# A change to a kernel

A Trainium2 kernel in raw Bass. Each change is traced through the code before it is run; then its result is given, and at the end why.

## The inputs

The reference program's inputs, by name, type and shape:

~~~text
x: float32 [32, 128, 128]
cond_1024: float32 [32, 128]
ctx_1024: float32 [32, 77, 128]
L0_xcond_W_mod: float32 [128, 768]
L0_xcond_b_mod: float32 [768]
L0_xcond_W_qkv: float32 [128, 384]
L0_xcond_b_qkv: float32 [384]
L0_xcond_W_proj: float32 [128, 128]
L0_xcond_b_proj: float32 [128]
L0_xcond_W_qc: float32 [128, 128]
L0_xcond_b_qc: float32 [128]
L0_xcond_W_kvc: float32 [128, 256]
L0_xcond_b_kvc: float32 [256]
L0_xcond_W_cproj: float32 [128, 128]
L0_xcond_b_cproj: float32 [128]
L0_xcond_W_mlp1: float32 [128, 512]
L0_xcond_b_mlp1: float32 [512]
L0_xcond_W_mlp2: float32 [512, 128]
L0_xcond_b_mlp2: float32 [128]
~~~

## The kernel

This version passes the check below. Parts that the changes do not touch are left out, as marked.

~~~python
from contextlib import ExitStack
import concourse.bass as bass
from concourse import mybir
B, T, C = 32, 128, 128
H, D = 16, 8
S = 77
F = 512
G = 2
NPAIR = B // G
GT, GS = G * T, G * S
NF = F // 128
MG = 4
NGRP = B // MG
# ... lines 14 to 19 stand in the diff
HALF = 64
KROWS = 62
ROWSTEP = 8
NM = H // 2
# ... lines 24 to 39 left out
MISC = [("max_c1", "back3", 0), ("proj_c", "back4", 1),
# ... lines 41 to 52 left out
        self.par = k % 2
# ... lines 54 to 56 left out
    def first(self, m=1):
        return isinstance(self.n, int) and self.n < m
# ... lines 59 to 72 left out
    def last(self, n=0):
# ... lines 74 to 77 left out
        at = next(n for n, (name, _, unit) in enumerate(uses) if (name, unit) == (stream, u))
# ... lines 79 to 89 left out
        slot, at = self, names.index(name)
# ... lines 91 to 99 left out
LOOP = (2, (NPAIR - 2) // 2)
# ... lines 101 to 110 left out
def block_kernel(nc, x, cond, ctx, w_mod, b_mod, w_qkv, b_qkv, w_proj, b_proj, w_qc, b_qc, w_kvc, b_kvc,
# ... lines 112 to 115 left out
    with es:
        def sb(name, shape, dt=f32):
            return es.enter_context(nc.sbuf_tensor(name, shape, dt))
        def pairbuf(name, shape, dt=f32):
            return [sb(f"{name}{i}", shape, dt) for i in range(2)]
        sems = {}
# ... lines 122 to 124 left out
        xs = sb("xs", [T, B, C])
        ctx_sb = sb("ctx_sb", [S, B, C])
        cond_sb = sb("cond_sb", [B, C])
        wmod_sb = sb("wmod_sb", [C, 6 * C])
        wqkv_sb = sb("wqkv_sb", [C, 3 * C])
        wproj_sb = sb("wproj_sb", [C, C])
        wqc_sb = sb("wqc_sb", [C, C])
        wkvc_sb = sb("wkvc_sb", [C, 2 * C])
        wcproj_sb = sb("wcproj_sb", [C, C])
        w1_sb = sb("w1_sb", [C, F])
        w2_sb = sb("w2_sb", [128, NF, C])
        wdh = sb("wdh", [C, 4, C])
        bmod_sb = sb("bmod_sb", [C, 6])
        bdh = sb("bdh", [C, 4])
        bv_sb = sb("bv_sb", [C, 2])
        bo_sb = sb("bo_sb", [C, 3])
        b1_sb = sb("b1_sb", [128, NF])
        bo2 = sb("bo2", [C, 2])
        ident = sb("ident", [128, 128])
        ident16 = sb("ident16", [128, 128], bf16)
        condT = sb("condT", [C, B])
# ... lines 146 to 152 stand in the diff
        qk_st = pairbuf("qk_st", [128, NM, 2, GT], bf16)
        qkc_st = pairbuf("qkc_st", [128, NM, 2, GT], bf16)
        v_m = pairbuf("v_m", [T, G, H, 32])
        vc_m = pairbuf("vc_m", [T, G, H, 32])
        ln = {}
        for kind, rows in (("x", T), ("ctx", S), ("x1", T)):
# ... lines 159 to 165 left out
        qkcp = sb("qkcp", [C, 2, 3, GT], bf16)
# ... lines 167 to 180 left out
        for kind in ("s", "c"):
            att[kind] = dict(sum=sb(f"{kind}_sum", [128, G, 2, T]),
                             rden=sb(f"{kind}_rden", [T, 2 * G, 8]),
                             o=sb(f"{kind}_o", [T, 2 * G, 8, D]))
# ... lines 185 to 195 stand in the diff
        m_ve = sb("m_ve", [T, MG])
# ... lines 197 to 203 left out
        wide = [es.enter_context(nc.psum_tensor(f"wide{i}", [128, 2, 512], f32)) for i in range(2)]
        ps_max, ps_st = wide
        ps_o = es.enter_context(nc.psum_tensor("ps_o", [128, 512], f32))
# ... lines 207 to 220 stand in the diff
                     "m_stats_set m_mv_set m_ve_set m_rstd_set m_n_set m_nt_ps m_nT_set m_h_ps m_hT_set m_y_ps "
# ... lines 222 to 228 left out
        def w(eng, name, value):
            eng.wait_ge(sems[name], value)
# ... lines 231 to 244 left out
        def batches(p):
            return bass.ds(2 * p.n, G) if not isinstance(p.n, int) else slice(2 * p.n, 2 * p.n + G)
        def column(tile, p, b):
            return tile[:, batch(p, b)]
# ... lines 249 to 251 left out
        u32 = mybir.dt.uint32
        block = es.enter_context(nc.Block())
        @block.sync
# ... lines 255 to 291 stand in the diff
                        sp.dma_start(dst[c:128:ROWSTEP], parts[:].rearrange("c a p t -> c (a p) t")[:, a:b + 4:b + 3 - a]
# ... lines 293 to 297 left out
            def slot(s):
# ... lines 299 to 330 left out
                if a:
                    w(sp, "qk1_set", a.n + 1)
                    stack(qk_st[a.par], qkp, f"qk_in{a.par}", 1)
                    w(sp, "qk2_set", a.n + 1)
                    stack(qk_st[a.par], qkp, f"qk_in{a.par}", 2)
                if f:
# ... lines 337 to 348 stand in the diff
                    sp.dma_start(w1_sb[:], w_mlp1).then_inc(sems["w12_in"], 16)
                    sp.dma_start(w2_sb[:], w_mlp2.rearrange("(k f) c -> f k c", k=NF)).then_inc(sems["w12_in"], 16)
            slots(sp, slot, between)
            def store(g, par):
                w(sp, "m_out_set", g + 1)
                src = m_out[par][:]
                at = bass.ds(g, 1) if not isinstance(g, int) else slice(g, g + 1)
                dst = out.rearrange("(g b) t c -> g t b c", b=MG)[at].rearrange("o t b c -> t (o b) c")
                sp.dma_start(dst, src).then_inc(sems[f"out{par}"], 16)
# ... lines 358 to 363 left out
        def _(pool):
            nc.gpsimd.memset(ident[:], 0.0).then_inc(sems["z_pool"], 1)
            pool.wait_ge(sems["z_pool"], 1)
            nc.gpsimd.affine_select(out=ident[:], in_=ident[:], compare_op=ALU.not_equal, fill=1.0, base=0,
                                    pattern=[[-1, 128]], channel_multiplier=1).then_inc(sems["z_pool"], 1)
            pool.wait_ge(sems["z_pool"], 2)
            nc.gpsimd.tensor_copy(ident16[:], ident[:]).then_inc(sems["id_set"], 1)
# ... lines 371 to 376 stand in the diff
                nc.gpsimd.tensor_tensor(L["ve"][:], L["mv"][:, :, 1], eps_sb[0:L["rows"], 0:G],
                                        ALU.add).then_inc(sems[f"{kind}_ve_set"], 1)
# ... lines 379 to 383 left out
            def halves(p, rest, dst, name):
                nc.gpsimd.tensor_copy(dst[1], rest).then_inc(sems[f"{name}1_set"], 1)
                w(pool, f"{name}1_set", p.n + 1)
                nc.gpsimd.tensor_tensor(dst[2], rest, dst[1], ALU.subtract).then_inc(sems[f"{name}2_set"], 1)
            def parts(p, whole, dst, rest, ready, name, loaded):
# ... lines 389 to 395 left out
                w(pool, f"{name}h_set", p.n + 1)
# ... lines 397 to 409 stand in the diff
                hold(pool, counted, NU * p.n + 2 * b + 2)
                nc.gpsimd.tensor_copy(nmt[:, b, 0], mxt[:, b]).then_inc(sems[high], 1)
                w(pool, high, 2 * p.n + b + 1)
                nc.gpsimd.tensor_tensor(nmt[:, b, 1], mxt[:, b], nmt[:, b, 0], ALU.subtract).then_inc(sems[both], 1)
            def m_rstd_step(g):
                w(pool, "m_mv_set", g + 1)
                nc.gpsimd.tensor_tensor(m_ve[:], m_mv[:, :, 1], eps_sb[:, 0:MG], ALU.add).then_inc(sems["m_ve_set"], 1)
                w(pool, "m_ve_set", g + 1)
# ... lines 418 to 435 stand in the diff
                    parts(f, qcx[:], [qkcp[:, 0, n] for n in range(3)], qcr[:], "qc0_set", "qc", "qkc_in")
                if s.last(2):
                    m_rstd_step(0)
# ... lines 439 to 447 stand in the diff
                    split_max(h, 1, mx, nm, "mx_set", "nmh_set", "nm_set", "mts_ps")
                if a:
                    if not a.first():
                        q = a.shift(-1)
# ... lines 452 to 463 stand in the diff
                    rstd("x", far)
                if d:
                    parts(d, kcx[:].rearrange("c (b k) -> c b k", b=G), key_parts,
# ... lines 467 to 496 stand in the diff
        @block.vector
# ... lines 498 to 535 stand in the diff
                    last = nc.vector.bn_stats(L["stats"][:, b], src(b))
# ... lines 537 to 543 left out
            def normalise(kind, p, src, taken):
# ... lines 545 to 548 left out
                for b in range(G):
# ... lines 550 to 560 stand in the diff
            def ctx_of(p):
                return lambda b: ctx_sb[:, batch(p, b)].rearrange("t o c -> t (o c)")
            def maxima(p, u, ready, mxt, keys, done, split):
# ... lines 564 to 568 left out
                nc.vector.reduce_max(mxt[:, b].rearrange("q (x r) -> q r x", r=2)[:, r], src, AX.X,
                                     negate=True).then_inc(sems[done], 1)
            def attention_out(p, kind, job, ready, rden_name, name, taken):
                src = ps_misc[BANK[job]][:].rearrange("q (r m x) -> q r m x", r=2 * G, x=2 * D)
                w(dve, ready, p.n + 1)
                nc.vector.reciprocal(att[kind]["rden"][:], src[:, :, :, D]).then_inc(sems[rden_name], 1)
# ... lines 575 to 577 left out
                nc.vector.tensor_tensor(att[kind]["o"][:], src[:, :, :, 0:D],
                                        att[kind]["rden"][:].unsqueeze(3).to_broadcast([T, 2 * G, 8, D]),
                                        ALU.mult).then_inc(sems[name], 1)
            def rest(psum, bias, part, dst):
                return nc.vector.scalar_tensor_tensor(dst, psum, bias, part, ALU.add, ALU.subtract)
            def residual(p, ready, job, name):
                w(dve, ready, p.n + 1)
# ... lines 585 to 600 stand in the diff
                at = bass.ds(MG * g + b, 1) if not isinstance(g, int) else slice(MG * g + b, MG * g + b + 1)
                return xs[:, at].rearrange("t o c -> t (o c)")
# ... lines 603 to 619 left out
            def m_residual(g, par, first=False):
# ... lines 621 to 623 left out
                nc.vector.tensor_tensor(m_out[par][:], xs[:, group(g)],
                                        ps_yt[:, :].rearrange("t (b c) -> t b c", b=MG), ALU.add).then_inc(sems["m_out_set"], 1)
            def slot(s):
                far, a, h, d, f, e, z = (s.pair(n) for n in ("far", "ahead", "here", "back1", "back2", "back3", "back4"))
                for t in range(BEATS):
                    if t == 3 and s.last(2):
                        dve.wait_ge(sems["x2_set"], NPAIR - 3)
# ... lines 631 to 634 left out
                        residual(z, "projc_ps", "proj_c", "x2_set")
# ... lines 636 to 642 stand in the diff
                        aggregate("x1", d)
# ... lines 644 to 653 left out
                    if t == 4 and a:
# ... lines 655 to 657 left out
                        rest(ps_misc[BANK["qk"]][:, 0:GT], bdh[:, 0:1], qkp[:, 0, 0], qkr[:, 0])
                        rest(ps_misc[BANK["qk"]][:, GT:2 * GT], bdh[:, 1:2], qkp[:, 1, 0],
                             qkr[:, 1]).then_inc(sems["qkr_set"], 1)
# ... lines 661 to 685 stand in the diff
            m_residual(0, 0, True)
# ... lines 687 to 693 left out
            m_residual(NGRP - 2, 0)
# ... lines 695 to 702 stand in the diff
                    w(act, pv, NU * p.n + u - 1)
                nc.scalar.activation(dst[u % 2][:].rearrange("k x q -> k (x q)"), ps_st[:].rearrange("k s x -> k (s x)"),
# ... lines 705 to 736 left out
                    act.wait_ge(sems["b1_in"], 16)
# ... lines 738 to 741 left out
            def m_gate(g, par, first=False):
                w(act, "m_y_ps", g + 1)
                for b in range(MG):
                    last = nc.scalar.activation(m_y[par][:, b * T:(b + 1) * T], ps_y[:, b * T:(b + 1) * T], ACT.Identity,
                                                bias=one(gb_m, g, b), scale=one(mod[:, 5], g, b))
                last.then_inc(sems["m_y_set"], 1)
            def spread(n, src):
                w(act, "gbc_ps", n + 1)
                nc.scalar.activation(gate_bc[:, 4 * n:4 * n + 4].rearrange("p b c -> p (b c)"), src,
                                     ACT.Copy).then_inc(sems["gbc_set"], 1)
            def slot(s):
                a, h, d, f, e, z = (s.pair(n) for n in ("ahead", "here", "back1", "back2", "back3", "back4"))
                for t in range(BEATS):
                    if t == 6 and s.last(2):
                        m_modulate(0, 0, True)
                    if t == 3 and s.last(1):
# ... lines 758 to 767 stand in the diff
                        w(act, "qc_ps", f.n + 1)
                        if f.first():
                            act.wait_ge(sems["bc_in"], 16 * 4)
                        else:
                            w(act, "qcr_set", f.n)
                        nc.scalar.activation(qcx[:], ps_misc[BANK["q_c"]][:, 0:GT], ACT.Identity,
                                             bias=bdh[:, 2:3]).then_inc(sems["qc0_set"], 1)
# ... lines 775 to 781 left out
                            act.wait_ge(sems["mod_set"], 1)
# ... lines 783 to 798 left out
                            act.wait_ge(sems["bd_in"], 16 * 4)
# ... lines 800 to 811 left out
                            act.wait_ge(sems["zvc_set"], 1)
                            act.wait_ge(sems["bc_in"], 16 * 4)
# ... lines 814 to 819 left out
                    if t == 7 and d:
                        w(act, "x1t_ps", d.n + 1)
                        nc.scalar.activation(x1T[:], ps_misc[BANK["x1_t"]][:, 0:GT], ACT.Copy).then_inc(sems["x1T_set"], 1)
# ... lines 823 to 828 left out
                    if use:
# ... lines 830 to 835 stand in the diff
                            act.wait_ge(sems["zv_set"], 1)
                        if not a.first(2):
                            w(act, "pv_ps", NU * (a.n - 1))
                        values(v_m[a.par], T, ps_misc[BANK["v"]][:, 0:G * C]).then_inc(sems["v_set"], 1)
# ... lines 840 to 862 left out
        def _(pe):
            mm, tr = nc.tensor.matmul, nc.tensor.transpose
            pe.wait_ge(sems["id_set"], 1)
            pe.wait_ge(sems["wm_in"], 16 * 2)
            tr(ps_max[:, 0, 0:B], cond_sb[:], ident[0:B, 0:B]).then_inc(sems["cond_t"], 1)
# ... lines 868 to 874 stand in the diff
                    job, p = before
# ... lines 876 to 878 left out
            def scores(p, u, st, keys, counted):
                b, r = divmod(u, 2)
                for j in range(4):
                    for s_ in range(2):
                        lo, m = HALF * s_, 2 * j + r
# ... lines 884 to 887 left out
            def scores_t(p, u, st, counted):
                b, r = divmod(u, 2)
                for j in range(4):
                    for s_ in range(2):
                        lo, m = HALF * s_, 2 * j + r
# ... lines 893 to 896 left out
            def values(p, u, probs, vt, counted):
                b, r = divmod(u, 2)
                at = u * T
                for s_ in range(2):
                    for j in range(4):
                        last = mm(ps_o[32 * j:32 * j + 32, at:at + T], vt[p.par][:, b, 4 * j + 2 * r + s_],
# ... lines 903 to 915 stand in the diff
                before = s.use_before(uses, stream, u)
# ... lines 917 to 929 left out
                    pe.wait_ge(sems["w12_in"], 16 * 2)
# ... lines 931 to 949 left out
            def slot(s):
# ... lines 951 to 979 left out
                for t in range(BEATS):
# ... lines 981 to 988 left out
                    if use:
# ... lines 990 to 993 left out
                        scores(p, u, qkc_st, S, "smaxc_ps")
                    use = s.unit(self_exp(t))
                    if use:
# ... lines 997 to 1003 stand in the diff
# ... lines 1004 to 1033 left out
                    if s.last(1):
                        if t in (0, 1):
                            pe.wait_ge(sems["mxc_set"], NU * NPAIR)
# ... lines 1037 to 1039 left out
                        if t in (5, 6):
                            pe.wait_ge(sems["expc_set"], NU * NPAIR)
# ... lines 1042 to 1044 left out
                    if t == 0 and e:
                        max_t("max_c1", e, 1, nmc, "nmc_set", "mtc_ps")
                    if t == 0 and z:
# ... lines 1048 to 1054 stand in the diff
                                last = mm(dst[i:i + 32, b * C:(b + 1) * C], ocT[:, b * T + i:b * T + i + 32], wcproj_sb[:],
# ... lines 1056 to 1063 stand in the diff
                    if t == 2 and h:
                        max_t("max_s0", h, 0, nm, "nm_set", "mts_ps")
                    if t == 2 and d:
                        flip_sums("o_t", "s", d, "sum_set", "ot_ps")
                    def rows_v():
                        dst = bank(s, "v")
                        for b in range(G):
                            last = mm(dst[:, b * C:(b + 1) * C], xmT[:, b * T:(b + 1) * T], wqkv_sb[:, 2 * C:3 * C],
                                      start=True, stop=True)
                        last.then_inc(sems["v_ps"], 1)
# ... lines 1074 to 1080 stand in the diff
                        w(pe, "xmT_set", a.n + 1)
# ... lines 1082 to 1094 left out
                    if t == 4 and d:
                        dst = bank(s, "proj")
                        w(pe, "oT_set", d.n + 1)
# ... lines 1098 to 1109 stand in the diff
                            for i in range(0, S, 32):
                                n = min(32, S - i)
# ... lines 1112 to 1120 left out
                    if t == 7 and e:
# ... lines 1122 to 1143 stand in the diff
            pe.wait_ge(sems["sumc_set"], NPAIR)
            m_down(0, 0, True)
            m_up(1, 1, chunks=range(2, NF))
            pe.wait_ge(sems["x2_set"], NPAIR)
# ... lines 1148 to 1181 left out
~~~

## The check

Each version is built for the chip and then run in the instruction-level simulator with its race detector on. The run must end, and the outputs must be finite and agree with the reference within bounds. A version can fail by a data race, a semaphore race, a deadlock, NaN or inf, wrong values, a read of memory that it has not written, or a refusal by the build. The simulator fills memory that was never written with NaN and refuses most reads of bytes that still belong to an earlier tile.

## Change 1, to the kernel above

~~~diff
--- before.py
+++ after.py
@@ -14,6 +14,8 @@
 NU = 4
 BEATS = 2 * NU
 EPS = 1e-6
+NG = 2 * B + 1
+PIECES = [0, G, B // 4, B // 2, 3 * B // 4, B]
 SCALE = float(D) ** -0.5
 COMBOS = [(0, 0), (0, 1), (1, 0), (1, 1), (0, 2), (2, 0)]
 NCMB = len(COMBOS)
@@ -146,7 +148,6 @@
         tanh_c = sb("tanh_c", [C, B])
         siluT = sb("siluT", [C, B])
         mod = sb("mod", [C, 6, B])
-        bo_bc = sb("bo_bc", [128, C])
         gb_m = sb("gb_m", [C, B])
         eps_sb = sb("eps_sb", [128, MG])
         mhalf = sb("mhalf", [128, MG])
@@ -185,11 +186,12 @@
         oT = sb("oT", [C, GT])
         ocT = sb("ocT", [C, GT])
         gate_bc = sb("gate_bc", [128, B, C])
-        gb_bc = sb("gb_bc", [128, B, C])
+        gsrc = sb("gsrc", [C, NG])
+        gres = sb("gres", [C, NG])
+        g3 = sb("g3", [C, 3, NG], bf16)
+        g_rows = sb("g_rows", [128, 3, C], bf16)
+        sel = sb("sel", [128, B], bf16)
         wg = sb("wg", [C, G, C])
-        bc3 = sb("bc3", [C, 3], bf16)
-        bcr = sb("bcr", [C, 1])
-        bc_rows = sb("bc_rows", [128, C], bf16)
         ones = sb("ones", [128, T], bf16)
         m_stats = sb("m_stats", [T, MG, 6])
         m_mv = sb("m_mv", [T, MG, 2])
@@ -207,14 +209,14 @@
         ps_misc = [es.enter_context(nc.psum_tensor(f"ps_misc{i}", [128, 512], f32)) for i in range(3)]
         ps_nt, ps_y, ps_yt = ps_misc[2], ps_o, ps_misc[0]
         ps_h = [wide[k // 2][:, k % 2] for k in range(4)]
-        for name in ("w_in wm_in wq_in bm_in bd_in b_in bc_in b1_in w12_in x_in0 x_in1 x_in2 x_in3 c_in0 c_in1 c_in2 c_in3 z_pool z_dve zq_set zk_set zv_set zvc_set "
-                     "pad_set id_set wdh_set cond_t condT_set "
-                     "tanh_set sig_set silu_set mod_ps mod_set bo_ps bo_set gb_set bc1_set bcr_set bc2_set bc3_set bc_ps bc_set "
+        for name in ("w_in wm_in wq_in bm_in bd_in b_in bc_in b1_in w12_in wc_in x_in0 x_in1 x_in2 x_in3 x_in4 c_in0 c_in1 c_in2 c_in3 c_in4 z_pool z_dve zq_set zk_set zv_set zvc_set "
+                     "pad_set id_set wdh_set wdc_set cond_t condT_set "
+                     "tanh_set sig_set silu_set mod_ps mod_set bo_ps bo_set gb_set gsrc_set g1_set gr_set g2_set g3_set g_ps g_set sel_set "
                      "xt_ps qk_ps v_ps ctxt_ps kvc_ps proj_ps x1t_ps qc_ps projc_ps mts_ps mtc_ps "
                      "smax_ps smaxc_ps st_ps stc_ps pv_ps pvc_ps ot_ps obt_ps oct_ps obct_ps "
                      "xmT_set qk0_set v_set cT_set kvc0_set x1T_set qc0_set exp_set expc_set "
                      "sum_set sumc_set oT_set ocT_set "
-                     "qch_set kch_set gbt_set gbc_ps gbc_set wg_set xb_set qkr_set kcr_set qcr_set mx_set mxc_set nmh_set nm_set nmch_set nmc_set nmT_set "
+                     "qch_set kch_set gbc_ps gbc_set wg_set qkr_set kcr_set qcr_set mx_set mxc_set nmh_set nm_set nmch_set nmc_set nmT_set "
                      "nmcT_set rden_set o_set rdenc_set oc_set x1_set x2_set "
                      "qk1_set qk2_set kc1_set kc2_set qc1_set qc2_set "
                      "qk_in0 qk_in1 qkc_in0 qkc_in1 m_in00 m_in01 m_in10 m_in11 mc_in00 mc_in01 mc_in10 mc_in11 "
@@ -255,37 +257,22 @@
         def _(sp):
             def o_rows(src):
                 return src.rearrange("(j r m) c -> r j m c", r=2, m=2 * D)
-            def halves(n, src, at, name):
-                for s_ in range(2):
-                    sp.dma_start(bdh[HALF * s_:HALF * (s_ + 1), n:n + 1],
-                                 src[at:at + C].rearrange("(m s d o) -> s d m o", s=2, d=D, o=1)[s_]
-                                 ).then_inc(sems[name], 16)
-            q4 = B // 4
-            def load(n):
-                sp.dma_start(xs[:, n * q4:(n + 1) * q4],
-                             x[n * q4:(n + 1) * q4].rearrange("b t c -> t b c")).then_inc(sems[f"x_in{n}"], 16)
-                sp.dma_start(ctx_sb[:, n * q4:(n + 1) * q4],
-                             ctx[n * q4:(n + 1) * q4].rearrange("b t c -> t b c")).then_inc(sems[f"c_in{n}"], 16)
+            def load_x(n):
+                lo, hi = PIECES[n:n + 2]
+                sp.dma_start(xs[:, lo:hi], x[lo:hi].rearrange("b t c -> t b c")).then_inc(sems[f"x_in{n}"], 16)
+            def load_c(n):
+                lo, hi = PIECES[n:n + 2]
+                sp.dma_start(ctx_sb[:, lo:hi], ctx[lo:hi].rearrange("b t c -> t b c")).then_inc(sems[f"c_in{n}"], 16)
             sp.dma_start(cond_sb[:], cond).then_inc(sems["wm_in"], 16)
             sp.dma_start(wmod_sb[:], w_mod).then_inc(sems["wm_in"], 16)
-            load(0)
+            load_x(0)
             sp.dma_start(wqkv_sb[:], w_qkv).then_inc(sems["wq_in"], 16)
-            with nc.allow_non_contiguous_dma(reason="bias columns"):
-                sp.dma_start(bmod_sb[:], b_mod.rearrange("(k c) -> c k", k=6)).then_inc(sems["bm_in"], 16)
-                halves(0, b_qkv, 0, "bd_in")
-                halves(1, b_qkv, C, "bd_in")
+            load_x(1)
+            for r in range(2):
+                sp.dma_start(wcproj_sb[r * C // 2:(r + 1) * C // 2], o_rows(w_cproj)[r]).then_inc(sems["w_in"], 16)
             for dst, src in ((wqc_sb, w_qc), (wkvc_sb, w_kvc)):
-                sp.dma_start(dst[:], src).then_inc(sems["wq_in"], 16)
-            for dst, src in ((wproj_sb, w_proj), (wcproj_sb, w_cproj)):
-                for r in range(2):
-                    sp.dma_start(dst[r * C // 2:(r + 1) * C // 2], o_rows(src)[r]).then_inc(sems["w_in"], 16)
-            with nc.allow_non_contiguous_dma(reason="bias columns"):
-                for n, (src, at) in enumerate(((b_qkv, 2 * C), (b_kvc, C))):
-                    for r in range(2):
-                        sp.dma_start(bv_sb[r * C // 2:(r + 1) * C // 2, n:n + 1],
-                                     o_rows(src[at:at + C].rearrange("(c o) -> c o", o=1))[r]).then_inc(sems["b_in"], 16)
-                for n, src in enumerate((b_proj, b_cproj, b_mlp2)):
-                    sp.dma_start(bo_sb[:, n:n + 1], src.rearrange("(c o) -> c o", o=1)).then_inc(sems["b_in"], 16)
+                sp.dma_start(dst[:], src).then_inc(sems["wc_in"], 16)
+            load_c(0)
             def stack(dst, parts, name, last):
                 for c, (a, b) in enumerate(COMBOS):
                     if max(a, b) == last:
@@ -337,12 +324,16 @@
                     w(sp, "nmcT_set", 2 * f.n + 1)
                     max_rows(qkc_st[f.par], 0, nmcT, f"mc_in{f.par}0")
             def between(s):
-                if -1 <= s <= 1:
-                    load(s + 2)
                 if s == -1:
-                    with nc.allow_non_contiguous_dma(reason="bias columns"):
-                        halves(2, b_qc, 0, "bc_in")
-                        halves(3, b_kvc, 0, "bc_in")
+                    load_c(1)
+                    load_x(2)
+                if s == 0:
+                    load_x(3)
+                    load_c(2)
+                if s == 1:
+                    load_x(4)
+                    load_c(3)
+                    load_c(4)
                 if s == 1:
                     with nc.allow_non_contiguous_dma(reason="bias columns"):
                         sp.dma_start(b1_sb[:], b_mlp1.rearrange("(k c) -> c k", k=NF)).then_inc(sems["b1_in"], 16)
@@ -371,6 +362,20 @@
             nc.gpsimd.memset(eps_sb[:], EPS).then_inc(sems["z_pool"], 1)
             nc.gpsimd.memset(mhalf[:], -0.5).then_inc(sems["z_pool"], 1)
             pool.wait_ge(sems["z_pool"], 4)
+            for par in range(2):
+                nc.gpsimd.memset(qk_st[par][:, :, 1].bitcast(u32), 0x3F803F80).then_inc(sems["zk_set"], 1)
+            nc.gpsimd.tensor_tensor(sel[:], ident16[:, 0:B], ident16[:, B:2 * B], ALU.add).then_inc(sems["sel_set"], 1)
+            for vt in vc_m:
+                nc.gpsimd.memset(vt[:], 0.0).then_inc(sems["z_pool"], 1)
+            pool.wait_ge(sems["sel_set"], 1)
+            nc.gpsimd.tensor_tensor(sel[:], sel[:], ident16[:, 2 * B:3 * B], ALU.add).then_inc(sems["sel_set"], 1)
+            nc.gpsimd.memset(g_rows[:], 0.0).then_inc(sems["sel_set"], 1)
+            pool.wait_ge(sems["z_pool"], 6)
+            for vt in vc_m:
+                for s_ in range(2):
+                    last = nc.gpsimd.memset(vt[0:S].rearrange("t b (m s) n -> t (b m) s n", s=2)[
+                        :, :, s_, 2 * D * s_ + D:2 * D * s_ + D + 1], 1.0)
+            last.then_inc(sems["zvc_set"], 1)
             def rstd(kind, p):
                 L = ln[kind]
                 w(pool, f"{kind}_mv_set", p.n + 1)
@@ -397,13 +402,6 @@
                 nc.gpsimd.tensor_tensor(rest, whole, dst[0], ALU.subtract).then_inc(sems[f"{name}r_set"], 1)
                 hold(pool, f"{name}r_set", p.n + 1)
                 halves(p, rest, dst, name)
-            def bias_rows(n):
-                if n == 0:
-                    w(pool, "bc_set", 1)
-                if n % 2 == 0:
-                    w(pool, "gbc_set", n // 2 + 1)
-                nc.gpsimd.tensor_tensor(gb_bc[:, 2 * n:2 * n + 2], gate_bc[:, 2 * n:2 * n + 2],
-                                        bo_bc[:].unsqueeze(1).to_broadcast([128, G, C]), ALU.mult).then_inc(sems["gbt_set"], 1)
             def split_max(p, b, mxt, nmt, counted, high, both, taken):
                 if not p.first():
                     w(pool, taken, 2 * p.n + b - 1)
@@ -418,18 +416,11 @@
                 nc.gpsimd.tensor_tensor(m_rstd[:], m_ve[:], mhalf[:, 0:MG], ALU.pow).then_inc(sems["m_rstd_set"], 1)
             def gated(p):
                 if p.first():
-                    w(pool, "gbc_set", 1)
+                    w(pool, "gbc_set", 2 * NF)
                 else:
                     w(pool, "proj_ps", p.n)
-                    if isinstance(p.n, int) and p.n == 1:
-                        w(pool, "gbc_set", 8)
                 nc.gpsimd.tensor_tensor(wg[:], wproj_sb[:].unsqueeze(1).to_broadcast([C, G, C]), gate_bc[:, batches(p)],
                                         ALU.mult).then_inc(sems["wg_set"], 1)
-                w(pool, "x_n_set", p.n + 1)
-                if isinstance(p.n, int):
-                    w(pool, "gbt_set", min(p.n + 1, NPAIR))
-                nc.gpsimd.tensor_tensor(xs[:, batches(p)], xs[:, batches(p)], gb_bc[:, batches(p)],
-                                        ALU.add).then_inc(sems["xb_set"], 1)
             def slot(s):
                 far, a, h, d, f = (s.pair(n) for n in ("far", "ahead", "here", "back1", "back2"))
                 if f:
@@ -439,9 +430,6 @@
                 if h:
                     split_max(h, 0, mx, nm, "mx_set", "nmh_set", "nm_set", "mts_ps")
                     rstd("ctx", h)
-                early = isinstance(s.i, int) and 1 <= 2 * s.i + s.k <= 3
-                if early:
-                    bias_rows(4 * (2 * s.i + s.k))
                 if d:
                     gated(d)
                 if h:
@@ -452,12 +440,8 @@
                         w(pool, f"qk_in{q.par}", 16 * NCMB * (q.turn + 1))
                     hold(pool, "qkr_set", a.n + 1)
                     halves(a, qkr[:], [qkp[:, :, n] for n in range(3)], "qk")
-                if early:
-                    bias_rows(4 * (2 * s.i + s.k) + 1)
                 if d:
                     rstd("x1", d)
-                if early:
-                    bias_rows(4 * (2 * s.i + s.k) + 2)
                 if f:
                     split_max(f, 0, mxc, nmc, "mxc_set", "nmch_set", "nmc_set", "mtc_ps")
                 if far:
@@ -467,30 +451,21 @@
                           kcr[:].rearrange("c (b k) -> c b k", b=G), "kvc0_set", "kc", "qkc_in")
                 if f:
                     split_max(f, 1, mxc, nmc, "mxc_set", "nmch_set", "nmc_set", "mtc_ps")
-                if early:
-                    bias_rows(4 * (2 * s.i + s.k) + 3)
-                if h and h.first():
-                    for n in range(4):
-                        bias_rows(n)
-                if isinstance(s.i, int) and 2 * s.i + s.k == 3:
-                    w(pool, "gbt_set", NPAIR)
-                if far:
-                    if far.first():
-                        pool.wait_ge(sems["wq_in"], 16 * 3)
-                        for n, (src, at) in enumerate(((wqkv_sb, 0), (wqkv_sb, C), (wqc_sb, 0), (wkvc_sb, 0))):
-                            for s_ in range(2):
-                                last = nc.gpsimd.tensor_copy(
-                                    wdh[:, n, HALF * s_:HALF * (s_ + 1)].rearrange("c (d m) -> c d m", d=D),
-                                    src[:, at:at + C].rearrange("c (m s d) -> c s d m", s=2, d=D)[:, s_])
-                            last.then_inc(sems["wdh_set"], 1)
-                        for par in range(2):
-                            nc.gpsimd.memset(qk_st[par][:, :, 1].bitcast(u32), 0x3F803F80).then_inc(sems["zk_set"], 1)
-                        for par in range(2):
-                            nc.gpsimd.memset(qkc_st[par][:, :, 1].bitcast(u32), 0).then_inc(sems["z_pool"], 1)
-                        pool.wait_ge(sems["z_pool"], 6)
-                        for par in range(2):
-                            nc.gpsimd.memset(qkc_st[par][:, :, 1].rearrange("c m (b k) -> c m b k", b=G)[:, :, :, 0:S],
-                                             1.0).then_inc(sems["zk_set"], 1)
+                if a and a.first():
+                    pool.wait_ge(sems["wc_in"], 16 * 2)
+                    for n, src in ((2, wqc_sb), (3, wkvc_sb)):
+                        for s_ in range(2):
+                            last = nc.gpsimd.tensor_copy(
+                                wdh[:, n, HALF * s_:HALF * (s_ + 1)].rearrange("c (d m) -> c d m", d=D),
+                                src[:, 0:C].rearrange("c (m s d) -> c s d m", s=2, d=D)[:, s_])
+                        last.then_inc(sems["wdc_set"], 1)
+                    for par in range(2):
+                        nc.gpsimd.memset(qkc_st[par][:, :, 1].bitcast(u32), 0).then_inc(sems["z_pool"], 1)
+                    nc.gpsimd.memset(qkcp[:].bitcast(u32), 0).then_inc(sems["pad_set"], 1)
+                    pool.wait_ge(sems["z_pool"], 8)
+                    for par in range(2):
+                        nc.gpsimd.memset(qkc_st[par][:, :, 1].rearrange("c m (b k) -> c m b k", b=G)[:, :, :, 0:S],
+                                         1.0).then_inc(sems["zk_set"], 1)
             slots(pool, slot)
             with pool.Fori(1, NGRP) as g:
                 m_rstd_step(g)
@@ -498,38 +473,59 @@
         def _(dve):
             for st in qk_st:
                 nc.vector.memset(st[:, :, 0].bitcast(u32), 0).then_inc(sems["zq_set"], 1)
+            for vt in v_m:
+                nc.vector.memset(vt[:], 0.0).then_inc(sems["z_dve"], 1)
             dve.wait_ge(sems["cond_t"], 1)
             nc.vector.tensor_copy(condT[:], ps_max[:, 0, 0:B]).then_inc(sems["condT_set"], 1)
             dve.wait_ge(sems["tanh_set"], 1)
             nc.vector.tensor_scalar(tanh_c[:], tanh_c[:], 0.5, 0.5, ALU.mult, ALU.add).then_inc(sems["sig_set"], 1)
             dve.wait_ge(sems["sig_set"], 1)
             nc.vector.tensor_tensor(siluT[:], tanh_c[:], condT[:], ALU.mult).then_inc(sems["silu_set"], 1)
-            def tables():
-                dve.wait_ge(sems["mod_ps"], 1)
+            def tables(ks, n):
+                dve.wait_ge(sems["mod_ps"], n)
                 dve.wait_ge(sems["bm_in"], 16)
-                for k in range(6):
+                for k in ks:
                     last = nc.vector.tensor_scalar(mod[:, k], ps_max[:, 0, k * B:(k + 1) * B], bmod_sb[:, k:k + 1],
                                                    1.0 if k in (1, 4) else 0.0, ALU.add, ALU.add)
                 last.then_inc(sems["mod_set"], 1)
-            def bias_tables():
+            def head_columns():
+                dve.wait_ge(sems["wq_in"], 16)
+                for n in range(2):
+                    for s_ in range(2):
+                        last = nc.vector.tensor_copy(
+                            wdh[:, n, HALF * s_:HALF * (s_ + 1)].rearrange("c (d m) -> c d m", d=D),
+                            wqkv_sb[:, n * C:(n + 1) * C].rearrange("c (m s d) -> c s d m", s=2, d=D)[:, s_])
+                last.then_inc(sems["wdh_set"], 1)
+            def key_sums():
+                dve.wait_ge(sems["z_dve"], 2)
+                for vt in v_m:
+                    for s_ in range(2):
+                        last = nc.vector.memset(vt[:].rearrange("t b (m s) n -> t (b m) s n", s=2)[
+                            :, :, s_, 2 * D * s_ + D:2 * D * s_ + D + 1], 1.0)
+                last.then_inc(sems["zv_set"], 1)
+            def gate_rows():
+                dve.wait_ge(sems["mod_set"], 2)
+                nc.vector.tensor_copy(gsrc[:, 0:B], mod[:, 2])
                 dve.wait_ge(sems["bo_ps"], 1)
-                nc.vector.tensor_tensor(bo2[:], ps_misc[2][:, 0:2], bo_sb[:, 0:2], ALU.add).then_inc(sems["bo_set"], 1)
+                nc.vector.tensor_tensor(bo2[:], ps_max[:, 1, 0:2], bo_sb[:, 0:2], ALU.add).then_inc(sems["bo_set"], 1)
+                nc.vector.tensor_scalar(gb_m[:], mod[:, 5], bo_sb[:, 2:3], None, ALU.mult).then_inc(sems["gb_set"], 1)
                 dve.wait_ge(sems["bo_set"], 1)
-                dve.wait_ge(sems["mod_set"], 1)
-                nc.vector.tensor_scalar(gb_m[:], mod[:, 5], bo_sb[:, 2:3], None, ALU.mult).then_inc(sems["gb_set"], 1)
-                nc.vector.tensor_copy(bc3[:, 0:1], bo2[:, 1:2]).then_inc(sems["bc1_set"], 1)
-                dve.wait_ge(sems["bc1_set"], 1)
-                nc.vector.tensor_tensor(bcr[:], bo2[:, 1:2], bc3[:, 0:1], ALU.subtract).then_inc(sems["bcr_set"], 1)
-                dve.wait_ge(sems["bcr_set"], 1)
-                nc.vector.tensor_copy(bc3[:, 1:2], bcr[:]).then_inc(sems["bc2_set"], 1)
-                dve.wait_ge(sems["bc2_set"], 1)
-                nc.vector.tensor_tensor(bc3[:, 2:3], bcr[:], bc3[:, 1:2], ALU.subtract).then_inc(sems["bc3_set"], 1)
+                nc.vector.tensor_scalar(gsrc[:, B:2 * B], mod[:, 2], bo2[:, 0:1], None, ALU.mult)
+                nc.vector.tensor_copy(gsrc[:, 2 * B:NG], bo2[:, 1:2]).then_inc(sems["gsrc_set"], 1)
+                dve.wait_ge(sems["gsrc_set"], 1)
+                nc.vector.tensor_copy(g3[:, 0], gsrc[:]).then_inc(sems["g1_set"], 1)
+                dve.wait_ge(sems["g1_set"], 1)
+                nc.vector.tensor_tensor(gres[:], gsrc[:], g3[:, 0], ALU.subtract).then_inc(sems["gr_set"], 1)
+                dve.wait_ge(sems["gr_set"], 1)
+                nc.vector.tensor_copy(g3[:, 1], gres[:]).then_inc(sems["g2_set"], 1)
+                dve.wait_ge(sems["g2_set"], 1)
+                nc.vector.tensor_tensor(g3[:, 2], gres[:], g3[:, 1], ALU.subtract).then_inc(sems["g3_set"], 1)
                 nc.vector.memset(ones[:], 1.0)
-                nc.vector.memset(bc_rows[:], 0.0).then_inc(sems["z_dve"], 1)
-                dve.wait_ge(sems["bc_ps"], 1)
-                dve.wait_ge(sems["z_dve"], 2)
-                nc.vector.tensor_copy(bo_bc[:], ps_misc[2][:, C:2 * C])
-                nc.vector.tensor_copy(bc_rows[0:3], ps_misc[2][:].bitcast(bf16)[0:3, 0:C]).then_inc(sems["bc_set"], 1)
+                dve.wait_ge(sems["g_ps"], 1)
+                dve.wait_ge(sems["sel_set"], 3)
+                rows = ps_max[:, 1].bitcast(bf16)
+                nc.vector.tensor_copy(g_rows[0:3 * B, 0:2].rearrange("r n c -> r (n c)"), rows[0:3 * B, C:3 * C])
+                nc.vector.tensor_copy(g_rows[0:3, 2], rows[0:3, 3 * C:4 * C]).then_inc(sems["g_set"], 1)
             def stats(kind, p, src):
                 L = ln[kind]
                 for b in range(G):
@@ -550,11 +546,9 @@
                     last = nc.vector.tensor_scalar(L["xn"][:, b], src(b), L["mv"][:, b, 0:1], L["rstd"][:, b:b + 1],
                                                    ALU.subtract, ALU.mult)
                 last.then_inc(sems[f"{kind}_n_set"], 1)
-            def arrived(name, p, rest_at):
-                if p.first():
-                    dve.wait_ge(sems[f"{name}0"], 16)
-                elif isinstance(p.n, int) and p.n == rest_at:
-                    for n in range(1, 4):
+            def arrived(name, p, pieces):
+                if isinstance(p.n, int) and p.n in pieces:
+                    for n in pieces[p.n]:
                         dve.wait_ge(sems[f"{name}{n}"], 16)
             def x_of(p):
                 return lambda b: xs[:, batch(p, b)].rearrange("t o c -> t (o c)")
@@ -585,16 +579,6 @@
                 nc.vector.tensor_tensor(xs[:, batches(p)], xs[:, batches(p)],
                                         ps_misc[BANK[job]][:, 0:GT].rearrange("t (b c) -> t b c", b=G),
                                         ALU.add).then_inc(sems[name], 1)
-            def around(tiles, keys, n, done):
-                for vt in tiles:
-                    last = nc.vector.memset(vt[:], 0.0)
-                last.then_inc(sems["z_dve"], 1)
-                dve.wait_ge(sems["z_dve"], n)
-                for vt in tiles:
-                    for s_ in range(2):
-                        last = nc.vector.memset(vt[0:keys].rearrange("t b (m s) n -> t (b m) s n", s=2)[
-                            :, :, s_, 2 * D * s_ + D:2 * D * s_ + D + 1], 1.0)
-                last.then_inc(sems[done], 1)
             def group(g):
                 return bass.ds(MG * g, MG) if not isinstance(g, int) else slice(MG * g, MG * g + MG)
             def one(g, b):
@@ -636,7 +620,6 @@
                     if t == 3 and d:
                         attention_out(d, "s", "o_t", "ot_ps", "rden_set", "o_set", "obt_ps")
                     if t == 5 and d:
-                        w(dve, "xb_set", d.n + 1)
                         residual(d, "proj_ps", "proj", "x1_set")
                         hold(dve, "x1_set", d.n + 1)
                         stats("x1", d, x_of(d))
@@ -661,25 +644,25 @@
                     if t == 0 and a:
                         normalise("x", a, x_of(a), "xt_ps")
                         if a.first():
-                            tables()
-                            around(v_m, T, 1, "zv_set")
+                            tables(range(2, 6), 2)
                             for st in qkc_st:
                                 nc.vector.memset(st[:, :, 0].bitcast(u32), 0).then_inc(sems["zq_set"], 1)
                     if t == 2 and h:
-                        arrived("c_in", h, 2 * LOOP[0] - 1)
+                        arrived("c_in", h, {0: (0,), 1: (1,), 3: (2, 3, 4)})
                         stats("ctx", h, ctx_of(h))
                         aggregate("ctx", h)
                     if t == 1 and far:
-                        arrived("x_in", far, 2 * LOOP[0])
+                        arrived("x_in", far, {0: (0,), 1: (1,), 4: (2,), 5: (3, 4)})
                         stats("x", far, x_of(far))
                         aggregate("x", far)
+                        if far.first():
+                            key_sums()
+                            tables(range(2), 1)
+                            head_columns()
                     if t == 7 and h:
                         normalise("ctx", h, ctx_of(h), "ctxt_ps")
-                    if t == 1 and h and h.first():
-                        bias_tables()
-                    if t == 4 and h and h.first():
-                        nc.vector.memset(qkcp[:].bitcast(u32), 0).then_inc(sems["pad_set"], 1)
-                        around(vc_m, S, 3, "zvc_set")
+                if a and a.first():
+                    gate_rows()
             slots(dve, slot)
             dve.wait_ge(sems["x2_set"], NPAIR)
             m_norm(2, 0)
@@ -695,8 +678,28 @@
             m_residual(NGRP - 1, 1)
         @block.scalar
         def _(act):
+            def o_rows(src):
+                return src.rearrange("(j r m) c -> r j m c", r=2, m=2 * D)
+            def halves(n, src, at, name):
+                for s_ in range(2):
+                    act.dma_start(bdh[HALF * s_:HALF * (s_ + 1), n:n + 1],
+                                  src[at:at + C].rearrange("(m s d o) -> s d m o", s=2, d=D, o=1)[s_]
+                                  ).then_inc(sems[name], 16)
+            with nc.allow_non_contiguous_dma(reason="bias columns"):
+                act.dma_start(bmod_sb[:], b_mod.rearrange("(k c) -> c k", k=6)).then_inc(sems["bm_in"], 16)
+                halves(0, b_qkv, 0, "bd_in")
+                halves(1, b_qkv, C, "bd_in")
             act.wait_ge(sems["condT_set"], 1)
             nc.scalar.activation(tanh_c[:], condT[:], ACT.Tanh, scale=0.5).then_inc(sems["tanh_set"], 1)
+            for r in range(2):
+                act.dma_start(wproj_sb[r * C // 2:(r + 1) * C // 2], o_rows(w_proj)[r]).then_inc(sems["w_in"], 16)
+            with nc.allow_non_contiguous_dma(reason="bias columns"):
+                for n, (src, at) in enumerate(((b_qkv, 2 * C), (b_kvc, C))):
+                    for r in range(2):
+                        act.dma_start(bv_sb[r * C // 2:(r + 1) * C // 2, n:n + 1],
+                                      o_rows(src[at:at + C].rearrange("(c o) -> c o", o=1))[r]).then_inc(sems["b_in"], 16)
+                for n, src in enumerate((b_proj, b_cproj, b_mlp2)):
+                    act.dma_start(bo_sb[:, n:n + 1], src.rearrange("(c o) -> c o", o=1)).then_inc(sems["b_in"], 16)
             def exps(p, u, ready, dst, name, pv):
                 w(act, ready, 2 * (NU * p.n + u + 1))
                 if u >= 2 or not p.first():
@@ -758,10 +761,6 @@
                         m_modulate(1, 1)
                     if t == 5 and s.last(1):
                         m_gelu(0, 0, range(0, 2))
-                    if h and h.first() and t >= 6:
-                        spread(t - 2, ps_misc[2][:])
-                    if d and d.first() and t <= 1:
-                        spread(6 + t, ps_misc[2][:])
                     if t == 0 and z:
                         copy(ocT[:], ps_misc[BANK["obc_t"]][:, 0:GT], "obct_ps", z, "ocT_set", "projc_ps")
                     if t == 0 and f:
@@ -830,6 +829,8 @@
                         exps(*use, "stc_ps", p_c, "expc_set", "pvc_ps")
                     if t == 1 and d:
                         sums(d, "s", ps_o, "pv_ps", "sum_set", "ot_ps")
+                    if t < 4 and h and h.first():
+                        spread(4 + t, ps_st[:, t % 2])
                     if t == 3 + (a.first() if a else 0) and a:
                         w(act, "v_ps", a.n + 1)
                         if a.first():
@@ -868,7 +869,8 @@
             pe.wait_ge(sems["silu_set"], 1)
             for k in range(6):
                 last = mm(ps_max[:, 0, k * B:(k + 1) * B], wmod_sb[:, k * C:(k + 1) * C], siluT[:], start=True, stop=True)
-            last.then_inc(sems["mod_ps"], 1)
+                if k in (1, 5):
+                    last.then_inc(sems["mod_ps"], 1)
             def bank(s, name):
                 before = s.job_before(name)
                 if before:
@@ -903,13 +905,14 @@
                                   probs[u % 2][:, 4 * s_ + j], start=(s_ == 0), stop=(s_ == 1))
                 last.then_inc(sems[counted], 1)
             def spread(n, dst):
-                if n >= 4:
-                    w(pe, "qkr_set", 2)
+                if n == 0:
+                    w(pe, "g_set", 1)
+                    w(pe, "sel_set", 3)
                 if n >= 2:
-                    w(pe, "gbc_set", n - 1 if n < 5 else n)
+                    w(pe, "gbc_set", n - 1)
                 for k in range(4):
                     b = 4 * n + k
-                    last = mm(dst[:, k * C:(k + 1) * C], mod[:, 2, b:b + 1].to_broadcast([C, 128]), ident[:],
+                    last = mm(dst[:, k * C:(k + 1) * C], sel[:, b:b + 1].to_broadcast([128, 128]), g_rows[:, 0],
                               start=True, stop=True)
                 last.then_inc(sems["gbc_ps"], 1)
             def ring_free(s, uses, stream, u, names):
@@ -997,7 +1000,7 @@
                         p, u = use
                         ring_free(s, EXP_RING, "self", u, exp_read)
                         if u == 0 and p.first():
-                            w(pe, "gbc_set", 4)
+                            w(pe, "gbc_set", 8)
                         if u % 2 == 0:
                             w(pe, f"m_in{p.par}{u // 2}", 16 * 2 * (p.turn + 1))
                         scores_t(p, u, qk_st, "st_ps")
@@ -1048,7 +1051,7 @@
                         dst = bank(s, "proj_c")
                         w(pe, "ocT_set", z.n + 1)
                         for i in range(0, T, 32):
-                            mm(dst[i:i + 32, 0:G * C], ones[:, i:i + 32], bc_rows[:].unsqueeze(1).to_broadcast([128, G, C]),
+                            mm(dst[i:i + 32, 0:G * C], ones[:, i:i + 32], g_rows[:, 2].unsqueeze(1).to_broadcast([128, G, C]),
                                start=True, stop=False)
                         for b in range(G):
                             for i in range(0, T, 32):
@@ -1056,8 +1059,6 @@
                                           start=False, stop=(b == G - 1))
                         last.then_inc(sems["projc_ps"], 1)
                     if t == 1 and d:
-                        if d.first():
-                            w(pe, "gbc_set", 8)
                         transposed("ctx_t", "ctx", d, S, "ctxt_ps")
                     if t == 1 and a:
                         transposed("x_t", "x", a, T, "xt_ps")
@@ -1074,7 +1075,7 @@
                     def rows_qk():
                         dst = bank(s, "qk")
                         if a.first():
-                            pe.wait_ge(sems["wdh_set"], 4)
+                            pe.wait_ge(sems["wdh_set"], 1)
                         mm(dst[:, 0:GT], wdh[:, 0], xmT[:], start=True, stop=True)
                         mm(dst[:, GT:2 * GT], wdh[:, 1], xmT[:], start=True, stop=True).then_inc(sems["qk_ps"], 1)
                     if t == 2 and a:
@@ -1098,12 +1099,17 @@
                         w(pe, "wg_set", d.n + 1)
                         for b in range(G):
                             for i in range(0, T, 32):
+                                mm(dst[i:i + 32, b * C:(b + 1) * C], column(sel, d, b).to_broadcast([128, 32]), g_rows[:, 1],
+                                   start=True, stop=False)
+                            for i in range(0, T, 32):
                                 last = mm(dst[i:i + 32, b * C:(b + 1) * C], oT[:, b * T + i:b * T + i + 32], wg[:, b],
-                                          start=True, stop=True)
+                                          start=False, stop=True)
                         last.then_inc(sems["proj_ps"], 1)
                     if t == 5 and d:
                         dst = bank(s, "kv_c")
                         w(pe, "cT_set", d.n + 1)
+                        if d.first():
+                            pe.wait_ge(sems["wdc_set"], 2)
                         for i in range(0, C, 32):
                             mm(dst[i:i + 32, 0:GS], wdh[:, 3, i:i + 32], cT[:], start=True, stop=True)
                         for b in range(G):
@@ -1122,22 +1128,19 @@
                         flip_out("obc_t", "c", e, "oc_set", "obct_ps")
                     if t == 7 and d:
                         project("q_c", d, wdh[:, 2], x1T[:], "x1T_set", "qc_ps")
-                    if h and h.first():
-                        if t == 1:
-                            pe.wait_ge(sems["w_in"], 16 * 4)
-                            pe.wait_ge(sems["b_in"], 16 * 7)
-                            mm(ps_misc[2][:, 0:1], wproj_sb[:], bv_sb[:, 0:1], start=True, stop=True)
-                            mm(ps_misc[2][:, 1:2], wcproj_sb[:], bv_sb[:, 1:2], start=True, stop=True).then_inc(sems["bo_ps"], 1)
-                        if t == 2:
-                            pe.wait_ge(sems["bc3_set"], 1)
-                            mm(ps_misc[2][:, C:2 * C], bo2[:, 0:1].to_broadcast([C, 128]), ident[:], start=True, stop=True)
-                            tr(ps_misc[2][:].bitcast(bf16)[0:3, 0:C], bc3[:], ident16[:]).then_inc(sems["bc_ps"], 1)
-                            pe.wait_ge(sems["bc_set"], 1)
-                        if t >= 5:
-                            spread(t - 1, ps_misc[2])
-                    if d and d.first() and t == 0:
-                        spread(7, ps_misc[2])
+                    if h and h.first() and t < 4:
+                        spread(4 + t, ps_st[:, t % 2])
                 if a and a.first():
+                    pe.wait_ge(sems["mod_set"], 2)
+                    pe.wait_ge(sems["w_in"], 16 * 4)
+                    pe.wait_ge(sems["b_in"], 16 * 7)
+                    mm(ps_max[:, 1, 0:1], wproj_sb[:], bv_sb[:, 0:1], start=True, stop=True)
+                    mm(ps_max[:, 1, 1:2], wcproj_sb[:], bv_sb[:, 1:2], start=True, stop=True).then_inc(sems["bo_ps"], 1)
+                    pe.wait_ge(sems["g3_set"], 1)
+                    rows = ps_max[:, 1].bitcast(bf16)
+                    for n in range(2):
+                        tr(rows[0:3 * B, (n + 1) * C:(n + 2) * C], g3[:, :, n * B:(n + 1) * B], ident16[:])
+                    tr(rows[0:3, 3 * C:4 * C], g3[:, :, 2 * B], ident16[:]).then_inc(sems["g_ps"], 1)
                     for n in range(4):
                         spread(n, ps_st[:, n % 2])
             slots(pe, slot)
~~~

### Trace

1. Hunks in order.
- Constants: `NG` = 65, `PIECES` = [0, 2, 8, 16, 24, 32].
- SBUF: `bo_bc`, `gb_bc`, `bc3`, `bcr`, `bc_rows` go; `gsrc`, `gres`, `g3`, `g_rows`, `sel` come.
- Semaphores: adds `wc_in`, `x_in4`, `c_in4`, `wdc_set`, `gsrc_set`, `g1_set`, `gr_set`, `g2_set`, `g3_set`, `g_ps`, `g_set`, `sel_set`; drops `bc1_set`, `bcr_set`, `bc2_set`, `bc3_set`, `bc_ps`, `bc_set`, `gbt_set`, `xb_set`. `bc_in` stays in the list.
- SP: `load` becomes `load_x` and `load_c`; `halves`, the bias loads except that of `b1_sb`, and the `wproj_sb` loads leave; `between` is rewritten.
- Pool: `sel`, `g_rows`, `vc_m`, `qk_st` set early; `bias_rows` and the `xs` bias add go; `wdh` columns 2, 3 and `qkcp` move to the first `a` slot.
- DVE: `tables` in two parts, `head_columns`, `key_sums`, `gate_rows`, new `arrived`.
- ACT: issues some loads; spreads read `ps_st`.
- PE: `mod_ps` counts 2, spreads use `sel` and `g_rows`, projection takes a bias matmul, `ps_max` bank 1 holds setup work.

2. `x_in` and `c_in`. Pair p covers batches 2p, 2p+1. Piece 0 is pair 0; piece 1 is batches 2 to 7, pairs 1 to 3; piece 2 is pairs 4 to 7; pieces 3 and 4 are pairs 8 to 15. For x the waits fall at pairs 0, 1, 4 and 5, and 5 takes pieces 3 and 4. For ctx, pair 3 takes pieces 2, 3 and 4. Each piece is waited for no later than its first use, and each name gets 16 once.

3. Does `sel` pick the right rows? `g3[:, :, n*B:(n+1)*B]` has 3 × 32 columns, so its transpose gives row 32·part + b. `sel` sums identity columns b, 32+b and 64+b, hence ones at those three rows. Their sum is the split gate. Rows 96 to 127 are zero from the Pool memset; `sel_set` reaches 3 after two adds and the memset, and both DVE and PE wait for 3.

4. Bank 1 of `ps_max`: the bo results occupy bytes 0 to 7, and the transposes bf16 columns 128 to 511, bytes 256 to 1023. PE writes bo, DVE reads after `bo_ps`, PE waits `g3_set` before transposing, DVE waits `g_ps`, and the first spread waits `g_set`. Each crossing is ordered.

5. `z_pool` is 4 before the `vc_m` memsets, 6 after them, 8 after the `qkc_st` memsets; the waits are 6 and 8. `z_dve` reaches 2 from the two `v_m` memsets, and `key_sums` waits 2. Both agree.

6. Projection: each 32-partition strip gets `start=True, stop=False` with `g_rows[:, 1]`, then `start=False`. The second b clears bits of the bank, but b = 0 is finished by then. The Trainium skill's PSUM page states that only the bits are cleared, not the data. The result is gate·proj + gate·bo, replacing the removed add into `xs`.

7. `mod_ps`: `if k in (1, 5): last.then_inc(...)`. DVE's `tables(range(2), 1)` reads `ps_max[:, 0]` columns 0 to 63 after count 1. PE goes straight on with k = 2 to 5 into columns 64 to 191 of the same bank. Is there an edge between them? In the printed lines DVE waits on nothing later from PE; stats, `aggregate` and `key_sums` only delay it. The Trainium skill's PSUM page counts a TensorE write with a VectorE read of one bank × quadrant as a collision even on disjoint columns. Time separates them in practice; no semaphore does. This stands as a possible conflict.

8. Moved weight loads. `w_in` gets two transfers from SP (`wcproj_sb`) and two from ACT (`wproj_sb`): 64, matching `16 * 4`. `b_in` gets 4 + 3 = 7 transfers on ACT, matching `16 * 7`. `wq_in` gets 16 and `head_columns` waits 16. `wc_in` gets 32 and Pool waits 32. `bm_in` gets 16. `bd_in` gets two `halves` calls of two transfers, 64, matching `act.wait_ge(sems["bd_in"], 16 * 4)`.

9. `bc_in`: who raises it now? Before, `between(-1)` ran `halves(2, b_qc, 0, "bc_in")` and `halves(3, b_kvc, 0, "bc_in")`, four transfers, exactly 64. That body is removed, with the SP `halves` itself. The new `s == -1` body has only `load_c(1)` and `load_x(2)`. The new ACT `halves` is called with 0 and 1, both for `"bd_in"`. No added line carries `"bc_in"` outside the name list.

10. Could an unprinted line still raise it? Such a line would be unchanged, and an unchanged one using SP's `halves` would have lost its definition. An extra unchanged transfer would also have put the old total above the exact 64 waited for, and nothing printed suggests one. The value stays 0.

11. The waits remain: `if f.first(): act.wait_ge(sems["bc_in"], 16 * 4)` before `qcx`, and the one after `act.wait_ge(sems["zvc_set"], 1)`. At whichever is met first ACT stops with 0 against 64. Its later work never issues: `kvc0_set` does not rise, so Pool's `parts` for the first cross keys stops, the cross scores never come, and PE and SP wait too. Nothing downstream can raise `bc_in`.

12. Other order: `wdc_set` reaches 2 before PE uses `wdh` columns 3 and 2; `gated` waits `2 * NF` = 8 spreads, and four plus four are issued. Whether `self_exp(t)` starts unit 0 before beat 4 rests on left-out lines, so the wait for `gbc_set` 8 is not judged.

13. Weighing. The shared bank in step 7 is possible and depends on how the detector treats disjoint columns with no edge. The missing `b_qc` and `b_kvc` column loads stop ACT on every schedule. The forecast is a hang on `bc_in`, with the bank conflict as the lesser alternative.

Verdict before the run: it deadlocks (chance of passing: 3 in 100).

### Result

The version was refused by the build.

~~~text
AssertionError: matmul: the stationary operand (lhsT) lowers to [[195, 128], [65, 3], [1, 32]], which must be a [K, M] pattern with exactly one free dimension (got 3 dims including the partition dim); slice or rearrange lhsT so its free dims merge (the compiler back end: "RHS AP can only have one free dimension")
  line 863, in block_kernel: @block.tensor
  line 1146, in _: slots(pe, slot)
  line 105, in slots: emit(Slot(s // 2, s % 2))
  line 1142, in slot: tr(rows[0:3 * B, (n + 1) * C:(n + 2) * C], g3[:, :, n * B:(n + 1) * B], ident16[:])
~~~

## Trying a fix

The message rejects the stationary operand of the first `tr`: `g3` has 195 elements per partition, and `g3[:, :, n * B:(n + 1) * B]` keeps two free dims, `[65, 3]` and `[1, 32]`. They cannot merge, since a part is `NG` = 65 elements and the slice takes 32. Change 1 set this off with the layout `[C, 3, NG]` and the three-part slice. The repair must keep row 32·part + b, which `sel` relies on. One transpose per part has one free dim and lands at partition 0, 32 or 64, so `g3`, its writers and `g_rows` stay as they are. The last `tr` has only `[65, 3]` and is legal. Apart from the message, steps 9 to 11 hold: `bc_in` has no producer against 64. Two `halves` calls on ACT give it back its four transfers.

~~~diff
--- before.py
+++ after.py
@@ -699,4 +699,6 @@
                         act.dma_start(bv_sb[r * C // 2:(r + 1) * C // 2, n:n + 1],
                                       o_rows(src[at:at + C].rearrange("(c o) -> c o", o=1))[r]).then_inc(sems["b_in"], 16)
+                halves(2, b_qc, 0, "bc_in")
+                halves(3, b_kvc, 0, "bc_in")
                 for n, src in enumerate((b_proj, b_cproj, b_mlp2)):
                     act.dma_start(bo_sb[:, n:n + 1], src.rearrange("(c o) -> c o", o=1)).then_inc(sems["b_in"], 16)
@@ -1140,5 +1142,6 @@
                     rows = ps_max[:, 1].bitcast(bf16)
                     for n in range(2):
-                        tr(rows[0:3 * B, (n + 1) * C:(n + 2) * C], g3[:, :, n * B:(n + 1) * B], ident16[:])
+                        for k in range(3):
+                            tr(rows[k * B:(k + 1) * B, (n + 1) * C:(n + 2) * C], g3[:, k, n * B:(n + 1) * B], ident16[:])
                     tr(rows[0:3, 3 * C:4 * C], g3[:, :, 2 * B], ident16[:]).then_inc(sems["g_ps"], 1)
                     for n in range(4):
~~~

Each transpose now has a stationary operand of 128 × 32 with one free dim, and the six outputs fill the same 96 rows and columns as before. `bc_in` reaches exactly 64 on a queue that waits for nothing behind it. The remaining risks are the `ps_max` bank shared by PE and DVE after the first `mod_ps`, and the wait for `gbc_set` 8, whose beat rests on left-out lines. Either may show now that the build gets further. Chance of passing: 66 in 100.

The patched version was refused by the build.

~~~text
AssertionError: matmul with a register-addressed operand needs every operand at partition 0; out starts at partition 32
  line 865, in block_kernel: @block.tensor
  line 1149, in _: slots(pe, slot)
  line 109, in slots: emit(Slot(i, 0))
  line 1104, in slot: mm(dst[i:i + 32, b * C:(b + 1) * C], column(sel, d, b).to_broadcast([128, 32]), g_rows[:, 1],
~~~

### A second try, on top of the first

The first fault is gone: the six transposes pass, and the build now stops at a fault they hid. The line is the bias matmul that change 1 added to the projection. In the emitted loop `Slot(i, 0)`, `column(sel, d, b)` gets its address from a register, and the strip loop puts `out` at `dst[i:i + 32]`, so `i` = 32 gives the partition of the message. With the column left register-addressed, the repair needs one output at partition 0. All columns of the broadcast are equal, so one matmul over `dst[:, ...]` with `[128, 128]` writes what four strips wrote, and its start clears all four quadrants before the fixed-address strips accumulate. A static copy of the column would need a buffer and an edge. The proj_c strips read fixed addresses and stay. As this is the last try, step 7's shared bank also gets a wait for `mod_set` 1 before `k` = 2.

~~~diff
--- before.py
+++ after.py
@@ -871,4 +871,6 @@
             pe.wait_ge(sems["silu_set"], 1)
             for k in range(6):
+                if k == 2:
+                    pe.wait_ge(sems["mod_set"], 1)
                 last = mm(ps_max[:, 0, k * B:(k + 1) * B], wmod_sb[:, k * C:(k + 1) * C], siluT[:], start=True, stop=True)
                 if k in (1, 5):
@@ -1101,7 +1103,6 @@
                         w(pe, "wg_set", d.n + 1)
                         for b in range(G):
-                            for i in range(0, T, 32):
-                                mm(dst[i:i + 32, b * C:(b + 1) * C], column(sel, d, b).to_broadcast([128, 32]), g_rows[:, 1],
-                                   start=True, stop=False)
+                            mm(dst[:, b * C:(b + 1) * C], column(sel, d, b).to_broadcast([128, 128]), g_rows[:, 1],
+                               start=True, stop=False)
                             for i in range(0, T, 32):
                                 last = mm(dst[i:i + 32, b * C:(b + 1) * C], oT[:, b * T + i:b * T + i + 32], wg[:, b],
~~~

Every operand of the register-addressed matmul now starts at partition 0, and the strips add onto 128 written rows. The new wait cannot close a cycle in the printed lines: the first `tables` needs `mod_ps` 1, which PE gives at `k` = 1, and the loaded biases. What stays open is the beat of the first self scores against `gbc_set` 8, and any register-addressed operand in left-out lines, though those passed before. Chance of passing: 70 in 100.

The patched version passed the check.

The run confirms that the four repairs build together and pass the check; the patched version was not run on a chip. They cure both refusals and restore the `bc_in` transfers, but no run tested those transfers or the `mod_set` wait alone. That wait gives up the overlap of the `k` = 2 to 5 matmuls with the first `tables`. Putting `k` = 0 and 1 in `ps_max[:, 1]`, for both PE and DVE, would likely keep it.

## Why change 1 failed

Both rules come from the build's assertions: a stationary operand has exactly one free dimension, and a matmul with any register-addressed operand needs every operand at partition 0. Before the change, the bias transpose took the whole tile `bc3[:]`, `[C, 3]`, with one free dimension. The projection bias was added into `xs` on Pool through `gb_bc`, so this bias needed no matmul with a batch column of a table inside the emitted loop.

On a chip. The build refuses this version, so no program exists and nothing reaches a chip.

The trace in hindsight. Step 3 went wrong. It quoted the failing slice and went straight to "its transpose gives row 32·part + b". It worked out the values but assumed that 3 × 32 columns make one legal stationary operand. Step 4 placed the outputs of the same transposes without testing their input pattern.

Step 6 checked the starts and the sum of the projection but not the operands' addressing: `column(sel, d, b)` is register-addressed in the emitted loop, while three of the four strips start at partitions other than 0.

Steps 9 to 11 hold: no printed line raises `bc_in`, while `act.wait_ge(sems["bc_in"], 16 * 4)` remains. The patched version restores the four transfers. The hang itself was never run. Step 13 ranked it first as certain on every schedule, although a build refusal comes before any schedule.

Step 7's bank sharing is ordered in the patched version by the wait for `mod_set` 1. Whether the checker would have reported it was not run. The wait for `gbc_set` 8, which step 12 left unjudged, did not stop the patched version.

To carry over. When a change slices a multi-part tile as the stationary operand of a matmul or transpose, write out its steps and counts. A slice that spans several parts and takes a contiguous run of more than one but not all of each part's columns leaves two free dimensions that cannot merge, and the build refuses it; a single column of each part, as in `g3[:, :, 2 * B]`, leaves one. When an operand is addressed by a loop register, check also that every operand of that matmul, the output included, starts at partition 0.
